# Four-layer graph network with edge-biased attention over 96 nodes

A Trainium2 kernel in raw Bass, and a series of changes to it. Each change is traced through the code, then its result is given.

The sync queue streams 34 weight chunks into a six-slot `raw` ring. Scalar rounds each chunk into `w_hi`, vector writes the remainder into `w_lo` (both rings have five slots), and tensor multiplies three high and low products; the chunks in `WHOLE` are used straight from `raw`. Between the chunks, scalar and vector evacuate PSUM, add biases and form the operands, pool builds edge codes and masks, and tensor also computes adjacency matrices and attention. Order between engines is by explicit semaphores: `raw_in` for weight loads, `hi_done` and `lo_done` counted two per split chunk, `chunk_used` counted one per chunk other than `C_W1`, `consts` for pool's constants, and named events for the rest.

## The inputs

The reference program's inputs, by name, type and shape:

~~~text
x: float32 [96, 1024]
src: int32 [1536]
dst: int32 [1536]
edge_type_5: int32 [1536]
edge_weight: float32 [1536]
L0_gnn_edge_type_weights: float32 [4]
L0_gnn_wq: float32 [1024, 1024]
L0_gnn_bq: float32 [1024]
L0_gnn_wk: float32 [1024, 1024]
L0_gnn_bk: float32 [1024]
L0_gnn_wv: float32 [1024, 1024]
L0_gnn_bv: float32 [1024]
L0_gnn_wiq: float32 [1024, 1024]
L0_gnn_biq: float32 [1024]
L0_gnn_wik: float32 [1024, 1024]
L0_gnn_bik: float32 [1024]
L0_gnn_wiv: float32 [1024, 1024]
L0_gnn_biv: float32 [1024]
L0_gnn_wo: float32 [1024, 1024]
L0_gnn_bo: float32 [1024]
L1_gnn_bias: float32 [1024]
L2_gnn_W: float32 [1024, 1024]
L2_gnn_b: float32 [1024]
L3_gnn_W1: float32 [1024, 256]
L3_gnn_b1: float32 [256]
L3_gnn_W2: float32 [256, 1024]
L3_gnn_b2: float32 [1024]
~~~

## The kernel

This version passes the check below.

~~~python
from contextlib import ExitStack
import concourse.bass as bass
from concourse import mybir
N = 96
D = 1024
H = 16
DH = D // H
MID = 256
E = 1536
P = 128
KT = D // P
EC = E // P
HALF = 512
ETYPES = 4
EPS = 1e-5
SCALE = DH ** -0.5
NEG = 1.0e30
TPC = 2
CW = TPC * D
LAYERS = ["q", "k", "v", "iq", "ik", "iv", "o", "W"]
CPL = KT // TPC
C_W1 = len(LAYERS) * CPL
C_W2 = C_W1 + 1
NCHUNK = C_W2 + 1
WHOLE = {0, 1, 2, 22}
SPLIT = [c for c in range(NCHUNK) if c not in WHOLE]
RAW_RING = 6
SPLIT_RING = 5
WARM_UP = 12
KEEP_BUSY = (8, 9, 9)
def gnn_kernel(nc, x, weights, bias_t, bias_rows, b1_row, edge_cols, edge_w, edge_rows, type_w, out):
    f32, f32r, bf16, i32 = (mybir.dt.float32, mybir.dt.float32r, mybir.dt.bfloat16, mybir.dt.int32)
    ALU = mybir.AluOpType
    ACT = mybir.ActivationFunctionType
    AX = mybir.AxisListType
    ctx = ExitStack()
    with ctx:
        def sb(name, shape, dt=f32):
            return ctx.enter_context(nc.sbuf_tensor(name, shape, dt))
        def sem(name):
            return ctx.enter_context(nc.semaphore(name))
        raw = sb("raw", [P, RAW_RING, CW])
        w_hi = sb("w_hi", [P, SPLIT_RING, CW], f32r)
        w_lo = sb("w_lo", [P, SPLIT_RING, CW], f32r)
        set_a, set_b, set_c = ((sb(f"{n}_hi", [P, KT, N], f32r), sb(f"{n}_lo", [P, KT, N], f32r))
                               for n in ("set_a", "set_b", "set_c"))
        parts_of = {"h": set_a, "v": set_a, "ag": set_a, "q": set_b, "attn": set_b, "ah3": set_b,
                    "k": set_c, "ah2": set_c}
        h_t = sb("h_t", [P, KT, N])
        z_t = sb("z_t", [P, KT, N])
        xa = sb("xa", [N, D])
        xb = sb("xb", [N, D])
        u = sb("u", [N, D])
        y_sb = sb("y_sb", [N, D])
        arena = sb("arena", [P, 4096])
        onehot = arena[:, :].bitcast(bf16)
        dst_oh = onehot[:, 0:2304].rearrange("p (c a n) -> p c a n", c=EC, a=2)
        src_oh = onehot[:, 2304:6912].rearrange("p (c a n) -> p c a n", c=EC, a=4)
        probs = arena[0:N, 0:1536].rearrange("p (h m) -> p h m", h=H)
        q2t = arena[:, 1536:2304].rearrange("p (k n) -> p k n", k=KT)
        k2t = arena[:, 2304:3072].rearrange("p (k n) -> p k n", k=KT)
        probs_t = arena[0:N, 1536:3072].rearrange("p (h m) -> p h m", h=H)
        v2 = arena[0:N, 3072:4096]
        b_l2 = arena[0:N, 0:D]
        b2_tile = arena[0:N, 3072:4096]
        bt = sb("bt", [P, 6, KT])
        b1 = sb("b1", [1, MID])
        ecol_i = sb("ecol_i", [P, 3, EC], i32)
        ecol = sb("ecol", [P, 3, EC])
        ew = sb("ew", [P, EC])
        ew_parts = sb("ew_parts", [P, 3, EC], bf16)
        ew_rest = sb("ew_rest", [P, 2, EC])
        erow_i = sb("erow_i", [2, E], i32)
        erow = y_sb[0:2, :].bitcast(bf16)[:, 0:E]
        coef = sb("coef", [2, P], bf16)
        cell = sb("cell", [P, EC])
        later = sb("later", [P, P], bf16)
        junk = z_t[:].rearrange("p k n -> p (k n)").bitcast(bf16)
        n_later = sb("n_later", [P, EC])
        digit = sb("digit", [P, EC])
        tw = sb("tw", [P, ETYPES])
        spa = sb("spa", [P, ETYPES])
        spb = sb("spb", [P, ETYPES])
        sp = sb("sp", [P, ETYPES])
        code = sb("code", [P, EC])
        vtmp = sb("vtmp", [P, EC])
        vtmp2 = sb("vtmp2", [P, EC])
        iota_i = sb("iota_i", [P, N], i32)
        iota = sb("iota", [P, N])
        ident = sb("ident", [P, P])
        ones = sb("ones", [P, N])
        eps_t = sb("eps_t", [P, 1])
        table = sb("table", [P, 1])
        stats = sb("stats", [N, 4, 4, 6])
        mv = sb("mv", [N, 4, 2])
        std = sb("std", [N, 4])
        rstd = sb("rstd", [N, 4])
        cnt = sb("cnt", [N, 2, N])
        deg = sb("deg", [N, 2])
        dsq = sb("dsq", [N, 2])
        dinv = sb("dinv", [N, 2])
        half_a = sb("half_a", [N, 2, N])
        a2t = sb("a2t", [N, N])
        a3t = sb("a3t", [N, N])
        a_s = sb("a_s", [N, N])
        a2_sum = sb("a2_sum", [N, 1])
        w96t = sb("w96t", [N, N])
        mask = sb("mask", [N, N])
        cls = sb("cls", [N, N])
        cls_i = sb("cls_i", [N, N], i32)
        mtmp = sb("mtmp", [N, N])
        nmx = sb("nmx", [N, H])
        sm = sb("sm", [N, H])
        rs = sb("rs", [N, H])
        u1t = sb("u1t", [N, N])
        hid = y_sb[:, 0:MID]
        ps = ctx.enter_context(nc.psum_tensor("ps", [P, 8, HALF], f32))
        def place(h):
            return 4 * (2 * (h // 8) + h % 2) + h % 8 // 2
        def y_ps(i):
            return ps[0:N, 2 * i:2 * i + 2, :]
        PARTS = [(0, MID, MID + HALF), (1, MID + HALF, D), (2, 0, MID)]
        SL = [slice(a, b) for _, a, b in PARTS]
        def part_ps(i):
            bank, a, b = PARTS[i]
            return ps[0:N, bank, 0:b - a]
        raw_in = [sem(f"raw_in{i}") for i in range(RAW_RING)]
        hi_done = sem("hi_done")
        lo_done = sem("lo_done")
        chunk_used = sem("chunk_used")
        consts = sem("consts")
        S = {}
        def ev(name):
            if name not in S:
                S[name] = sem(name)
            return S[name]
        y_slot = {"q": 0, "k": 1, "v": 0, "iq": 1, "ik": 0, "iv": 1}
        block = ctx.enter_context(nc.Block())
        def raw_slot(c):
            return c % RAW_RING
        def wait_raw(eng, c):
            eng.wait_ge(raw_in[raw_slot(c)], 16 * (c // RAW_RING + 1))
        def split_index(c):
            return SPLIT.index(c)
        def columns(tile):
            return slice(0, CW) if tile is None else slice(tile * D, (tile + 1) * D)
        tr_order = ["q", "k", "v", "iq", "ik"]
        bias_of = {"q": 0, "k": 1, "v": 2, "iq": 3, "ik": 4}
        NCONST = 5 + EC
        @block.sync
        def _(sp_):
            sp_.dma_start(xa[:], x).then_inc(ev("x_in"), 16)
            for c in range(NCHUNK):
                old = c - RAW_RING
                if old >= 0:
                    if old in WHOLE:
                        sp_.wait_ge(chunk_used, old + 1)
                    else:
                        sp_.wait_ge(lo_done, TPC * (split_index(old) + 1))
                sp_.dma_start(raw[:, raw_slot(c), :], weights[c]).then_inc(raw_in[raw_slot(c)], 16)
                if c == 25:
                    sp_.wait_ge(ev("tr_h"), 2)
                    sp_.dma_start(u[:], bias_rows[0:1, :].partition_broadcast(N)).then_inc(ev("bo_in"), 16)
                if c == 27:
                    sp_.wait_ge(ev("tr_ik"), 2)
                    sp_.dma_start(y_sb[:], bias_rows[1:2, :].partition_broadcast(N)).then_inc(ev("l1b_in"), 16)
                if c == 29:
                    sp_.wait_ge(ev("probs_tr"), 4)
                    sp_.dma_start(b_l2, bias_rows[2:3, :].partition_broadcast(N)).then_inc(ev("l2b_in"), 16)
                if c == 31:
                    sp_.wait_ge(ev("attn_mm"), 4)
                    sp_.dma_start(b2_tile, bias_rows[3:4, :].partition_broadcast(N)).then_inc(ev("b2_in"), 16)
            sp_.wait_ge(ev("result"), 2)
            sp_.dma_start(out[:, MID:D], xa[:, MID:D]).then_inc(ev("stored0"), 16)
            sp_.wait_ge(ev("stored0"), 16)
        @block.gpsimd
        def _(pool):
            pool.iota(iota_i[:], pattern=[[1, N]], base=0, channel_multiplier=0).then_inc(consts, 1)
            pool.memset(ident[:], 0.0).then_inc(consts, 1)
            pool.memset(later[:], 1.0).then_inc(consts, 1)
            pool.wait_ge(consts, 3)
            pool.affine_select(out=ident[:], in_=ident[:], compare_op=ALU.not_equal, fill=1.0, base=0,
                               pattern=[[-1, P]], channel_multiplier=1).then_inc(consts, 1)
            pool.affine_select(out=later[:], in_=later[:], compare_op=ALU.is_gt, fill=0.0, base=0,
                               pattern=[[1, P]], channel_multiplier=-1).then_inc(consts, 1)
            for c in range(EC):
                pool.memset(digit[:, c:c + 1], 16.0 ** c).then_inc(consts, 1)
            pool.wait_ge(ev("ecol_f"), 1)
            step = ev("code_step")
            steps = [0]
            def chained(ins):
                steps[0] += 1
                ins.then_inc(step, 1)
                pool.wait_ge(step, steps[0])
            for t in range(ETYPES + 1):
                k = (t - 1) % ETYPES
                dst = code if t == 0 else vtmp
                chained(pool.tensor_scalar(dst[:], ecol[:, 2, :], float(t), 2.0 ** k, ALU.is_equal, ALU.mult))
                if t:
                    chained(pool.tensor_tensor(code[:], code[:], vtmp[:], ALU.add))
            pool.wait_ge(consts, NCONST)
            chained(pool.tensor_tensor(code[:], code[:], digit[:], ALU.mult))
            pool.wait_ge(ev("ew_in"), 16)
            chained(pool.tensor_copy(ew_parts[:, 0, :], ew[:]))
            chained(pool.tensor_tensor(ew_rest[:, 0, :], ew[:], ew_parts[:, 0, :], ALU.subtract))
            chained(pool.tensor_copy(ew_parts[:, 1, :], ew_rest[:, 0, :]))
            chained(pool.tensor_tensor(ew_rest[:, 1, :], ew_rest[:, 0, :], ew_parts[:, 1, :], ALU.subtract))
            chained(pool.tensor_copy(ew_parts[:, 2, :], ew_rest[:, 1, :]))
            pool.wait_ge(ev("onehots"), 2)
            for i in range(3):
                pool.tensor_tensor(src_oh[:, :, 1 + i, :], src_oh[:, :, 0, :],
                                   ew_parts[:, i, :].unsqueeze(2).broadcast_to((P, EC, N)),
                                   ALU.mult).then_inc(ev("edge_rows"), 1)
            pool.wait_ge(ev("last"), 1)
            chained(pool.tensor_tensor(code[:], code[:], n_later[:], ALU.mult))
            pool.tensor_tensor(dst_oh[:, :, 1, :], dst_oh[:, :, 0, :],
                               code[:].unsqueeze(2).broadcast_to((P, EC, N)), ALU.mult).then_inc(ev("edge_rows"), 1)
            pool.wait_ge(ev("present"), 1)
            pool.wait_ge(ev("classes"), 1)
            chained(pool.tensor_copy(cls[:], cls_i[:]))
            chained(pool.tensor_scalar(mask[:], mask[:], 1.0, NEG, ALU.subtract, ALU.mult))
            pool.wait_ge(ev("softplus"), 1)
            for j in range(ETYPES):
                k = (j + 1) % ETYPES
                chained(pool.tensor_scalar(mtmp[:], cls[:], float(j), sp[0:N, k:k + 1], ALU.is_equal, ALU.mult))
                last = pool.tensor_tensor(mask[:], mask[:], mtmp[:], ALU.add)
                if j < ETYPES - 1:
                    chained(last)
            last.then_inc(ev("mask"), 1)
            for b in range(4):
                pool.wait_ge(ev("row_sum"), b + 1)
                pool.tensor_tensor(probs[:, 4 * b:4 * b + 4, :], probs[:, 4 * b:4 * b + 4, :],
                                   rs[:, 4 * b:4 * b + 4].unsqueeze(2).broadcast_to((N, 4, N)),
                                   ALU.mult).then_inc(ev("normalized"), 1)
            pool.wait_ge(ev("bo_in"), 16)
            pool.tensor_tensor(xa[:], xa[:], u[:], ALU.add).then_inc(ev("x_bo"), 1)
            pool.wait_ge(ev("l2b_in"), 16)
            pool.wait_ge(ev("a2_sum"), 1)
            pool.tensor_tensor(b_l2, b_l2, a2_sum[:].broadcast_to((N, D)), ALU.mult).then_inc(ev("l2b_rows"), 1)
            pool.wait_ge(ev("l1b_in"), 16)
            for i in range(2):
                pool.wait_ge(ev("stats1"), i + 1)
                pool.tensor_tensor(xa[:, SL[i]], xa[:, SL[i]], y_sb[:, SL[i]], ALU.add).then_inc(ev("x2_part"), 1)
            pool.wait_ge(ev("l2b_rows"), 1)
            pool.wait_ge(ev("x2"), 1)
            pool.tensor_tensor(xb[:], xa[:], b_l2, ALU.add).then_inc(ev("x2_b"), 1)
            pool.wait_ge(ev("b2_in"), 16)
            pool.wait_ge(ev("x3"), 1)
            pool.tensor_tensor(xa[:], xb[:], b2_tile, ALU.add).then_inc(ev("x3_b"), 1)
        @block.scalar
        def _(act):
            act.wait_ge(ev("eps"), 1)
            act.activation(table[:], eps_t[:], ACT.Sqrt).then_inc(ev("tables"), 1)
            act.dma_start(ecol_i[:], edge_cols).then_inc(ev("ecol_in"), 16)
            act.dma_start(erow_i[:], edge_rows).then_inc(ev("row_in"), 16)
            act.dma_start(tw[:], type_w).then_inc(ev("tw_in"), 16)
            act.dma_start(ew[:], edge_w).then_inc(ev("ew_in"), 16)
            act.dma_start(bt[:], bias_t).then_inc(ev("bt_in"), 16)
            act.dma_start(b1[:], b1_row).then_inc(ev("b1_in"), 16)
            def split(c, tile=None):
                if c in WHOLE:
                    return
                i = split_index(c)
                wait_raw(act, c)
                if i >= SPLIT_RING:
                    act.wait_ge(chunk_used, SPLIT[i - SPLIT_RING] + 1)
                s = columns(tile)
                act.activation(w_hi[:, i % SPLIT_RING, s], raw[:, raw_slot(c), s], ACT.Copy)\
                   .then_inc(hi_done, TPC if tile is None else 1)
            def evacuate(name):
                act.wait_ge(chunk_used, CPL * (LAYERS.index(name) + 1))
                i = tr_order.index(name)
                if i:
                    act.wait_ge(ev(f"tr_{tr_order[i - 1]}"), 2)
                for hf in range(2):
                    act.activation(y_sb[:, hf * HALF:(hf + 1) * HALF], y_ps(y_slot[name])[:, hf, :],
                                   ACT.Copy).then_inc(ev(f"y_{name}"), 1)
            def leading(name, src, per):
                for b in range(KT // per):
                    act.wait_ge(ev(f"{name}_t"), b + 1)
                    s = slice(per * b, per * b + per)
                    act.activation(parts_of[name][0][:, s, :], src[:, s, :], ACT.Copy).then_inc(ev(f"{name}_h"), 1)
            def leading_ps(name, tiles, per):
                for b in range(tiles // per):
                    act.wait_ge(ev(f"{name}_mm"), b + 1)
                    act.activation(parts_of[name][0][:, per * b:per * (b + 1), :],
                                   ps[:, 4 + b, 0:per * N].rearrange("p (k n) -> p k n", k=per),
                                   ACT.Copy).then_inc(ev(f"{name}_h"), 1)
            def root(i):
                act.wait_ge(ev(f"mv{i}"), 1)
                act.activation(std[:, i:i + 1], mv[:, i, 1:2], ACT.Sqrt, bias=eps_t[0:N, :]).then_inc(ev(f"std{i}"), 1)
            root(0)
            act.wait_ge(ev("row_in"), 16)
            act.activation(erow, erow_i[:], ACT.Copy).then_inc(ev("erow"), 1)
            act.wait_ge(ev("tr_h"), 2)
            act.wait_ge(ev("h_t"), 1)
            act.activation(h_t[:, 4:8, :], ps[:, 3, 0:4 * N].rearrange("p (k n) -> p k n", k=4),
                           ACT.Copy).then_inc(ev("h_t"), 1)
            leading("h", h_t, 4)
            act.wait_ge(ev("neg_abs"), 1)
            act.activation(spb[:], spa[:], ACT.Exp).then_inc(ev("sp_exp"), 1)
            act.wait_ge(ev("sp_exp"), 1)
            act.activation(sp[:], spb[:], ACT.Ln, bias=1.0).then_inc(ev("sp_ln"), 1)
            for c in range(3, 6):
                for tile in range(TPC):
                    split(c, tile)
            evacuate("q")
            for c in range(6, 8):
                for tile in range(TPC):
                    split(c, tile)
            split(8)
            leading("q", z_t, 4)
            split(9)
            evacuate("k")
            split(10)
            split(11)
            leading("k", z_t, 4)
            for c in range(12, 15):
                split(c)
            evacuate("v")
            split(15)
            split(16)
            act.wait_ge(ev("deg"), 2)
            act.activation(dsq[:], deg[:], ACT.Sqrt).then_inc(ev("dsq"), 1)
            act.wait_ge(chunk_used, 3 * CPL)
            leading("v", z_t, 4)
            split(17)
            split(18)
            evacuate("iq")
            for c in range(19, 21):
                split(c)
            split(21)
            evacuate("ik")
            act.wait_ge(ev("tables"), 1)
            act.activation(table[:], eps_t[:], ACT.Exp).then_inc(ev("tables"), 1)
            split(23)
            for b in range(4):
                if b == 2:
                    split(24)
                act.wait_ge(ev("row_max"), b + 1)
                for k in range(4):
                    h = 4 * b + k
                    last = act.activation(probs[:, h, :], probs[:, h, :], ACT.Exp, bias=nmx[:, h:h + 1], scale=-1.0,
                                          accum_out=sm[:, h:h + 1])
                last.then_inc(ev("exps"), 1)
            split(25, 0)
            for b in range(4):
                if b == 2:
                    split(25, 1)
                act.wait_ge(ev("probs_tr"), b + 1)
                act.activation(probs_t[:, 4 * b:4 * b + 4, :], ps[0:N, 4 + b, 0:4 * N].rearrange("p (h m) -> p h m", h=4),
                               ACT.Copy).then_inc(ev("probs_t"), 1)
            split(26, 0)
            leading("attn", z_t, 2)
            split(26, 1)
            split(27)
            split(28)
            act.wait_ge(ev("tables"), 2)
            act.activation(table[:], eps_t[:], ACT.Sqrt).then_inc(ev("tables"), 1)
            split(29)
            split(30)
            root(1)
            split(31)
            root(2)
            leading_ps("ah2", KT, 2)
            split(32)
            split(33)
            root(3)
            leading_ps("ah3", KT, 2)
            act.wait_ge(ev("hid_mm"), 1)
            for k in range(2):
                s = slice(k * P, (k + 1) * P)
                act.activation(hid[:, s], ps[0:N, 3, s], ACT.Relu).then_inc(ev("hid"), 1)
            leading_ps("ag", 2, 1)
            act.wait_ge(ev("result"), 3)
            act.dma_start(out[:, 0:MID], xa[:, 0:MID]).then_inc(ev("stored1"), 16)
            act.wait_ge(ev("stored1"), 16)
        @block.vector
        def _(dve):
            done = sem("dve_chain")
            chain = [0]
            def link(ins):
                chain[0] += 1
                ins.then_inc(done, 1)
                dve.wait_ge(done, chain[0])
            def split(c, tile=None):
                if c in WHOLE:
                    return
                i = split_index(c)
                dve.wait_ge(hi_done, TPC * i + (TPC if tile is None else tile + 1))
                s = columns(tile)
                dve.tensor_tensor(w_lo[:, i % SPLIT_RING, s], raw[:, raw_slot(c), s],
                                  w_hi[:, i % SPLIT_RING, s].bitcast(f32), ALU.subtract)\
                   .then_inc(lo_done, TPC if tile is None else 1)
            def add_bias(name, dst, banks):
                for b in range(2):
                    dve.wait_ge(ev(f"tr_{name}"), b + 1)
                    dve.tensor_tensor(dst[:, 4 * b:4 * b + 4, :],
                                      ps[:, banks[b], 0:4 * N].rearrange("p (k n) -> p k n", k=4),
                                      bt[:, bias_of[name], 4 * b:4 * b + 4].unsqueeze(2).broadcast_to((P, 4, N)),
                                      ALU.add).then_inc(ev(f"{name}_t"), 1)
            def rest(name, src, per, blocks):
                for b in blocks:
                    dve.wait_ge(ev(f"{name}_h"), b + 1)
                    s = slice(per * b, per * b + per)
                    hi, lo = parts_of[name]
                    dve.tensor_tensor(lo[:, s, :], src[:, s, :], hi[:, s, :].bitcast(f32),
                                      ALU.subtract).then_inc(ev(f"{name}_l"), 1)
            def rest_ps(name, tiles, per):
                for b in range(tiles // per):
                    s = slice(per * b, per * (b + 1))
                    hi, lo = parts_of[name]
                    dve.wait_ge(ev(f"{name}_h"), b + 1)
                    dve.tensor_tensor(lo[:, s, :], ps[:, 4 + b, 0:per * N].rearrange("p (k n) -> p k n", k=per),
                                      hi[:, s, :].bitcast(f32), ALU.subtract).then_inc(ev(f"{name}_l"), 1)
            def bn(i, seg, xt):
                return dve.bn_stats(stats[:, i, seg, :], xt)
            def aggregate(i, nseg):
                dve.bn_aggr(mv[:, i, :], stats[:, i, 0:nseg, :]).then_inc(ev(f"mv{i}"), 1)
            def reciprocal_std(i):
                dve.wait_ge(ev(f"std{i}"), 1)
                link(dve.reciprocal(rstd[:, i:i + 1], std[:, i:i + 1]))
            dve.memset(eps_t[:], EPS).then_inc(ev("eps"), 1)
            dve.memset(ones[:], 1.0).then_inc(ev("ones"), 1)
            link(dve.memset(coef[:], 1.0))
            dve.memset(coef[0:1, :], float(N)).then_inc(ev("coef"), 1)
            dve.wait_ge(ev("x_in"), 16)
            link(bn(0, 0, xa[:, 0:HALF]))
            link(bn(0, 1, xa[:, HALF:D]))
            aggregate(0, 2)
            dve.wait_ge(consts, 1)
            link(dve.tensor_copy(iota[:], iota_i[:]))
            dve.wait_ge(ev("mv0"), 1)
            for hf in range(2):
                s = slice(hf * HALF, (hf + 1) * HALF)
                if hf:
                    reciprocal_std(0)
                    dve.wait_ge(consts, 5)
                    dve.tensor_scalar(a_s[:], ident[0:N, 0:N], rstd[:, 0:1], None, ALU.mult).then_inc(ev("scale0"), 1)
                dve.tensor_scalar(u[:, s], xa[:, s], mv[:, 0, 0:1], 0.0, ALU.subtract, ALU.max).then_inc(ev("h0"), 1)
            dve.wait_ge(ev("ecol_in"), 16)
            dve.tensor_copy(ecol[:], ecol_i[:]).then_inc(ev("ecol_f"), 1)
            dve.wait_ge(ev("ecol_f"), 1)
            def one_hots(oh, k):
                dve.tensor_tensor(oh[:, :, 0, :], iota[:].unsqueeze(1).broadcast_to((P, EC, N)),
                                  ecol[:, k, :].unsqueeze(2).broadcast_to((P, EC, N)),
                                  ALU.is_equal).then_inc(ev("onehots"), 1)
            dve.wait_ge(ev("tr_h"), 1)
            dve.tensor_copy(h_t[:, 0:4, :], ps[:, 2, 0:4 * N].rearrange("p (k n) -> p k n", k=4)).then_inc(ev("h_t"), 1)
            one_hots(src_oh, 0)
            one_hots(dst_oh, 1)
            rest("h", h_t, 4, range(2))
            dve.wait_ge(ev("tw_in"), 16)
            link(dve.tensor_scalar(spa[:], tw[:], -1.0, None, ALU.mult))
            dve.tensor_tensor(spa[:], spa[:], tw[:], ALU.min).then_inc(ev("neg_abs"), 1)
            link(dve.tensor_scalar(vtmp2[:], ecol[:, 0, :], float(N), None, ALU.mult))
            link(dve.tensor_tensor(cell[:], vtmp2[:], ecol[:, 1, :], ALU.add))
            dve.wait_ge(ev("cells"), 1)
            dve.wait_ge(consts, NCONST)
            cells_ps = ps[:, 5:8, :].rearrange("p b n -> p (b n)")
            for c in range(EC):
                s = slice(P * c, P * c + P)
                dve.scalar_tensor_tensor(out=junk[:, s], in0=cells_ps[:, s], scalar=cell[:, c:c + 1], in1=later[:],
                                         op0=ALU.is_equal, op1=ALU.mult, accum_out=n_later[:, c:c + 1])\
                   .then_inc(ev("counted"), 1)
                if c == 5:
                    split(2)
            dve.wait_ge(ev("counted"), EC)
            dve.tensor_scalar(n_later[:], n_later[:], 0.0, None, ALU.is_equal).then_inc(ev("last"), 1)
            for c in range(3, 8):
                for tile in range(TPC):
                    split(c, tile)
            dve.wait_ge(ev("bt_in"), 16)
            add_bias("q", z_t, (4, 7))
            split(8)
            rest("q", z_t, 4, range(2))
            split(9)
            split(10)
            dve.wait_ge(ev("graph_mm"), 2)
            dve.tensor_tensor(cnt[:, 0, :], ps[0:N, 5, 0:N], ident[0:N, 0:N], ALU.add).then_inc(ev("cnt0"), 1)
            link(dve.scalar_tensor_tensor(out=cls[:], in0=ident[0:N, 0:N], scalar=0.5, in1=ps[0:N, 5, N:2 * N],
                                          op0=ALU.mult, op1=ALU.max))
            dve.tensor_scalar(mask[:], cls[:], 0.0, None, ALU.is_gt).then_inc(ev("present"), 1)
            dve.tensor_scalar(cls_i[:], cls[:].bitcast(i32), 23, 3, ALU.logical_shift_right, ALU.bitwise_and)\
               .then_inc(ev("classes"), 1)
            dve.tensor_copy(w96t[:], ps[0:N, 6, 0:N]).then_inc(ev("w96t"), 1)
            dve.wait_ge(ev("cnt0"), 1)
            dve.tensor_reduce(deg[:, 0:1], cnt[:, 0, :], AX.X, ALU.add).then_inc(ev("deg"), 1)
            add_bias("k", z_t, (4, 7))
            split(11)
            rest("k", z_t, 4, range(2))
            split(12)
            split(13)
            split(14)
            dve.wait_ge(ev("cnt_tr"), 1)
            link(dve.tensor_copy(cnt[:, 1, :], ps[0:N, 5, 2 * N:3 * N]))
            dve.tensor_reduce(deg[:, 1:2], cnt[:, 1, :], AX.X, ALU.add).then_inc(ev("deg"), 1)
            add_bias("v", z_t, (4, 7))
            split(15)
            split(16)
            rest("v", z_t, 4, range(2))
            dve.wait_ge(ev("dsq"), 1)
            link(dve.reciprocal(dinv[:], dsq[:]))
            for i in range(2):
                dve.tensor_scalar(half_a[:, i, :], cnt[:, i, :], dinv[:, i:i + 1], None,
                                  ALU.mult).then_inc(ev("half_a"), 1)
            dve.wait_ge(ev("sp_ln"), 1)
            link(dve.tensor_scalar(spa[:], tw[:], 0.0, None, ALU.max))
            dve.tensor_tensor(sp[:], sp[:], spa[:], ALU.add).then_inc(ev("softplus"), 1)
            split(17)
            split(18)
            add_bias("iq", q2t, (4, 5))
            split(19)
            dve.wait_ge(ev("half_tr"), 2)
            dve.tensor_scalar(a2t[:], ps[0:N, 7, 0:N], dinv[:, 0:1], None, ALU.mult).then_inc(ev("adjacency"), 1)
            dve.tensor_scalar(a3t[:], ps[0:N, 7, N:2 * N], dinv[:, 1:2], None, ALU.mult).then_inc(ev("adjacency"), 1)
            split(20)
            split(21)
            add_bias("ik", k2t, (6, 7))
            dve.wait_ge(ev("mask"), 1)
            def row_maximum(b):
                s = slice(4 * b, 4 * b + 4)
                dve.wait_ge(ev("scores"), b + 1)
                link(dve.scalar_tensor_tensor(out=probs[:, s, :],
                                              in0=ps[0:N, 4 + b, 0:4 * N].rearrange("p (h m) -> p h m", h=4),
                                              scalar=-SCALE, in1=mask[:].unsqueeze(1).broadcast_to((N, 4, N)),
                                              op0=ALU.mult, op1=ALU.subtract))
                dve.tensor_reduce(nmx[:, s], probs[:, s, :], AX.X, ALU.min).then_inc(ev("row_max"), 1)
            def reciprocal_sum(b):
                s = slice(4 * b, 4 * b + 4)
                dve.wait_ge(ev("exps"), b + 1)
                dve.reciprocal(rs[:, s], sm[:, s]).then_inc(ev("row_sum"), 1)
            row_maximum(0)
            row_maximum(1)
            split(23)
            reciprocal_sum(0)
            reciprocal_sum(1)
            row_maximum(2)
            row_maximum(3)
            split(24)
            reciprocal_sum(2)
            reciprocal_sum(3)
            dve.wait_ge(ev("iv_half"), 1)
            dve.tensor_copy(v2[:, 0:HALF], y_ps(y_slot["iv"])[:, 0, :]).then_inc(ev("v2a"), 1)
            split(25, 0)
            dve.wait_ge(ev("iv_half"), 2)
            dve.tensor_copy(v2[:, HALF:D], y_ps(y_slot["iv"])[:, 1, :]).then_inc(ev("v2b"), 1)
            split(25, 1)
            for b in range(4):
                s = slice(2 * b, 2 * b + 2)
                dve.wait_ge(ev("attn_mm"), b + 1)
                dve.tensor_tensor(z_t[:, s, :], ps[:, 4 + b, 0:2 * N].rearrange("p (k n) -> p k n", k=2),
                                  bt[:, 5, s].unsqueeze(2).broadcast_to((P, 2, N)), ALU.add).then_inc(ev("attn_t"), 1)
                if b:
                    rest("attn", z_t, 2, [b - 1])
            rest("attn", z_t, 2, [3])
            split(26, 0)
            split(26, 1)
            split(27)
            dve.wait_ge(ev("row_mm"), 1)
            dve.tensor_copy(a2_sum[:], ps[0:N, 3, 0:1]).then_inc(ev("a2_sum"), 1)
            split(28)
            dve.wait_ge(ev("x_bo"), 1)
            for i in range(3):
                dve.wait_ge(ev("o_part"), i + 1)
                link(dve.tensor_tensor(xa[:, SL[i]], part_ps(i), xa[:, SL[i]], ALU.add))
                bn(1, i, xa[:, SL[i]]).then_inc(ev("stats1"), 1)
            dve.wait_ge(ev("stats1"), 3)
            aggregate(1, 3)
            dve.wait_ge(ev("mv1"), 1)
            dve.tensor_scalar(u[:, 0:N], xa[:, 0:N], mv[:, 1, 0:1], 0.0, ALU.subtract, ALU.max).then_inc(ev("u1"), 1)
            dve.wait_ge(ev("u1"), 1)
            dve.wait_ge(ev("l1b_in"), 16)
            link(dve.tensor_tensor(xa[:, SL[2]], xa[:, SL[2]], y_sb[:, SL[2]], ALU.add))
            for i in range(2):
                dve.wait_ge(ev("x2_part"), i + 1)
                bn(2, i, xa[:, SL[i]])
                if i == 0:
                    dve.wait_ge(ev("tr_u1"), 1)
                    dve.tensor_copy(u1t[:], ps[0:N, 4, 0:N]).then_inc(ev("u1t"), 1)
            reciprocal_std(1)
            dve.wait_ge(ev("l1_mm"), 1)
            dve.scalar_tensor_tensor(out=xa[:, 0:N], in0=ps[0:N, 5, 0:N], scalar=rstd[:, 1:2], in1=xa[:, 0:N],
                                     op0=ALU.mult, op1=ALU.add).then_inc(ev("x2"), 1)
            dve.wait_ge(ev("x2"), 1)
            link(bn(2, 2, xa[:, SL[2]]))
            def norm_and_scale(i, xt, at, key):
                aggregate(i, 3)
                dve.wait_ge(ev(f"mv{i}"), 1)
                for hf in range(2):
                    s = slice(hf * HALF, (hf + 1) * HALF)
                    if hf:
                        reciprocal_std(i)
                        dve.tensor_scalar(a_s[:], at[:], rstd[:, i:i + 1], None, ALU.mult).then_inc(ev(f"as_{key}"), 1)
                    dve.tensor_scalar(u[:, s], xt[:, s], mv[:, i, 0:1], 0.0, ALU.subtract, ALU.max)\
                       .then_inc(ev(f"u_{key}"), 1)
            norm_and_scale(2, xa[:], a2t, "ah2")
            split(29, 0)
            rest_ps("ah2", KT, 2)
            split(29, 1)
            for c in range(30, 33):
                split(c)
            dve.wait_ge(ev("x2_b"), 1)
            for i in range(3):
                dve.wait_ge(ev("W_part"), i + 1)
                x3 = dve.tensor_tensor(xb[:, SL[i]], part_ps(i), xb[:, SL[i]], ALU.add)
                if i == 2:
                    x3.then_inc(ev("x3"), 1)
                    dve.wait_ge(ev("x3"), 1)
                else:
                    link(x3)
                link(bn(3, i, xb[:, SL[i]]))
            norm_and_scale(3, xb, a3t, "ah3")
            rest_ps("ah3", KT, 2)
            split(33)
            rest_ps("ag", 2, 1)
            dve.wait_ge(ev("x3_b"), 1)
            for i in range(3):
                dve.wait_ge(ev("W2_part"), i + 1)
                dve.tensor_tensor(xa[:, SL[i]], part_ps(i), xa[:, SL[i]], ALU.add).then_inc(ev("result"), 1)
        @block.tensor
        def _(pe):
            def mm(o, l, r, start, stop):
                return pe.matmul(o, l, r, start=start, stop=stop)
            whole_of = {"h": h_t, "v": z_t, "attn": z_t}
            def wait_split(c, tile):
                if c not in WHOLE:
                    pe.wait_ge(lo_done, TPC * split_index(c) + tile + 1)
            def operands(c, z):
                if c in WHOLE:
                    wait_raw(pe, c)
                    return [(whole_of[z], raw[:, raw_slot(c), :].rearrange("p (t n) -> p t n", t=TPC))]
                i = split_index(c)
                hi = w_hi[:, i % SPLIT_RING, :].rearrange("p (t n) -> p t n", t=TPC)
                lo = w_lo[:, i % SPLIT_RING, :].rearrange("p (t n) -> p t n", t=TPC)
                zh, zl = parts_of[z]
                return [(zh, hi), (zh, lo), (zl, hi)]
            def chunk(name, c, z, tiles=range(TPC)):
                pairs = operands(c, z)
                for t in tiles:
                    wait_split(c, t)
                    kt = TPC * (c % CPL) + t
                    for pi, (zp, w) in enumerate(pairs):
                        for hf in range(2):
                            last = mm(y_ps(y_slot[name])[:, hf, :], zp[:, kt, :], w[:, t, hf * HALF:(hf + 1) * HALF],
                                      kt == 0 and pi == 0, kt == KT - 1 and pi == len(pairs) - 1)
                if TPC - 1 in tiles:
                    last.then_inc(chunk_used, 1)
            def last_chunks(chunks, kt0, z, outs, part_done, first=False, between=None,
                            z_ready=None):
                pairs = [operands(c, z) for c in chunks]
                for oi, (acc, a, b) in enumerate(outs):
                    for ci, c in enumerate(chunks):
                        for t in range(TPC):
                            if oi == 0:
                                wait_split(c, t)
                                if z_ready:
                                    pe.wait_ge(z_ready, t + 1)
                            kt = kt0 + TPC * ci + t
                            for pi, (zp, w) in enumerate(pairs[ci]):
                                stop = c == chunks[-1] and t == TPC - 1 and pi == len(pairs[ci]) - 1
                                last = mm(acc, zp[:, kt, :], w[:, t, a:b], first and ci == 0 and t == 0 and pi == 0, stop)
                        if oi == len(outs) - 1 and c != chunks[-1]:
                            last.then_inc(chunk_used, 1)
                    last.then_inc(part_done, 1)
                    if oi == 0 and between:
                        between()
                pe.wait_ge(part_done, len(outs))
                pe.nop().then_inc(chunk_used, 1)
            def transposes(name, banks):
                for b in range(2):
                    pe.wait_ge(ev(f"y_{name}"), b + 1)
                    for k in range(4):
                        kt = 4 * b + k
                        last = pe.transpose(ps[:, banks[b], k * N:(k + 1) * N], y_sb[:, kt * P:(kt + 1) * P],
                                            ident[0:N, 0:N])
                    last.then_inc(ev(f"tr_{name}"), 1)
            def keep_busy(n):
                for _ in range(n):
                    mm(ps[:, 6, 0:P], ident[:], ident[:], True, True)
            pe.wait_ge(consts, 5)
            keep_busy(WARM_UP)
            pe.wait_ge(ev("scale0"), 1)
            for b in range(2):
                pe.wait_ge(ev("h0"), b + 1)
                for k in range(4):
                    kt = 4 * b + k
                    last = mm(ps[:, 2 + b, k * N:(k + 1) * N], u[:, kt * P:(kt + 1) * P], a_s[:], True, True)
                last.then_inc(ev("tr_h"), 1)
            pe.wait_ge(ev("h_t"), 1)
            chunk("q", 0, "h", (0,))
            pe.wait_ge(ev("coef"), 1)
            pe.wait_ge(ev("erow"), 1)
            for b in range(3):
                last = mm(ps[:, 5 + b, :], coef[:], erow[:, b * HALF:(b + 1) * HALF], True, True)
            last.then_inc(ev("cells"), 1)
            chunk("q", 0, "h", (1,))
            pe.wait_ge(ev("h_t"), 2)
            pe.wait_ge(ev("h_l"), 2)
            for c in range(1, 4):
                chunk("q", c, "h")
            chunk("k", 4, "h")
            transposes("q", (4, 7))
            for c in range(5, 8):
                chunk("k", c, "h")
            pe.wait_ge(ev("edge_rows"), 4)
            for c in range(EC):
                last = mm(ps[0:N, 5, 0:2 * N], src_oh[:, c, 0, :], dst_oh[:, c, :, :].rearrange("p a n -> p (a n)"),
                          c == 0, c == EC - 1)
            last.then_inc(ev("graph_mm"), 1)
            for c in range(EC):
                for i in range(3):
                    last = mm(ps[0:N, 6, 0:N], dst_oh[:, c, 0, :], src_oh[:, c, 1 + i, :],
                              c == 0 and i == 0, c == EC - 1 and i == 2)
            last.then_inc(ev("graph_mm"), 1)
            pe.wait_ge(ev("y_q"), 2)
            chunk("v", 8, "h")
            pe.wait_ge(ev("q_t"), 2)
            transposes("k", (4, 7))
            for c in range(9, 12):
                chunk("v", c, "h")
            pe.wait_ge(ev("q_l"), 2)
            pe.wait_ge(ev("y_k"), 2)
            chunk("iq", 12, "q")
            pe.wait_ge(ev("cnt0"), 1)
            pe.transpose(ps[0:N, 5, 2 * N:3 * N], cnt[:, 0, :], ident[0:N, 0:N]).then_inc(ev("cnt_tr"), 1)
            pe.wait_ge(ev("k_t"), 2)
            transposes("v", (4, 7))
            for c in range(13, 16):
                chunk("iq", c, "q")
            pe.wait_ge(ev("k_l"), 2)
            pe.wait_ge(ev("y_v"), 2)
            chunk("ik", 16, "k")
            pe.wait_ge(ev("v_t"), 2)
            pe.wait_ge(ev("deg"), 2)
            transposes("iq", (4, 5))
            chunk("ik", 17, "k")
            pe.wait_ge(ev("half_a"), 2)
            for i in range(2):
                pe.transpose(ps[0:N, 7, i * N:(i + 1) * N], half_a[:, i, :], ident[0:N, 0:N]).then_inc(ev("half_tr"), 1)
            for c in range(18, 20):
                chunk("ik", c, "k")
            pe.wait_ge(ev("v_l"), 2)
            pe.wait_ge(ev("y_iq"), 2)
            chunk("iv", 20, "v", (0,))
            pe.wait_ge(ev("w96t"), 1)
            pe.wait_ge(ev("adjacency"), 2)
            transposes("ik", (6, 7))
            chunk("iv", 20, "v", (1,))
            pe.wait_ge(ev("iq_t"), 2)
            pe.wait_ge(ev("ik_t"), 2)
            for pair in range(2):
                for k in range(4):
                    for odd in range(2):
                        kt = 4 * pair + k
                        r = slice(DH * odd, DH * odd + DH)
                        last = mm(ps[0:N, 4 + 2 * pair + odd, k * N:(k + 1) * N], q2t[r, kt, :], k2t[r, kt, :], True, True)
                        if k == 3:
                            last.then_inc(ev("scores"), 1)
            chunk("iv", 21, "v")
            def transpose_probs(banks):
                for b in banks:
                    pe.wait_ge(ev("normalized"), b + 1)
                    for k in range(4):
                        last = pe.transpose(ps[0:N, 4 + b, k * N:(k + 1) * N], probs[:, 4 * b + k, :], ident[0:N, 0:N])
                    last.then_inc(ev("probs_tr"), 1)
            last_chunks([22, 23], 4, "v", [(y_ps(1)[:, hf, :], hf * HALF, (hf + 1) * HALF) for hf in range(2)],
                        ev("iv_half"), between=lambda: transpose_probs(range(2)))
            transpose_probs(range(2, 4))
            for b in range(4):
                pe.wait_ge(ev("v2b" if b >= 2 else "v2a"), 1)
                pe.wait_ge(ev("probs_t"), 2 * (b // 2) + 2)
                for k in range(4):
                    h = 4 * b + k
                    r = slice(DH * (h % 2), DH * (h % 2) + DH)
                    c0 = (k // 2) * N
                    last = mm(ps[r, 4 + b, c0:c0 + N], v2[:, h * DH:(h + 1) * DH], probs_t[:, place(h), :], True, True)
                last.then_inc(ev("attn_mm"), 1)
            def residual_layer(c0, z, blocks, part_done):
                for ci in range(CPL - 2):
                    pe.wait_ge(blocks, ci + 1)
                    pairs = operands(c0 + ci, z)
                    for t in range(TPC):
                        wait_split(c0 + ci, t)
                        kt = TPC * ci + t
                        for pi, (zp, w) in enumerate(pairs):
                            for i, (_, a, b) in enumerate(PARTS):
                                last = mm(part_ps(i), zp[:, kt, :], w[:, t, a:b], kt == 0 and pi == 0, False)
                    last.then_inc(chunk_used, 1)
                pe.wait_ge(blocks, CPL)
                last_chunks([c0 + 2, c0 + 3], 4, z, [(part_ps(i), a, b) for i, (_, a, b) in enumerate(PARTS)], part_done)
            pe.wait_ge(ev("ones"), 1)
            mm(ps[0:N, 3, 0:1], a2t[:], ones[0:N, 0:1], True, True).then_inc(ev("row_mm"), 1)
            residual_layer(6 * CPL, "attn", ev("attn_l"), ev("o_part"))
            keep_busy(KEEP_BUSY[0])
            pe.wait_ge(ev("u1"), 1)
            pe.transpose(ps[0:N, 4, 0:N], u[:, 0:N], ident[0:N, 0:N]).then_inc(ev("tr_u1"), 1)
            pe.wait_ge(ev("u1t"), 1)
            mm(ps[0:N, 5, 0:N], u1t[:], w96t[:], True, True).then_inc(ev("l1_mm"), 1)
            keep_busy(KEEP_BUSY[1])
            def aggregation(key):
                pe.wait_ge(ev(f"as_{key}"), 1)
                for b in range(4):
                    pe.wait_ge(ev(f"u_{key}"), b // 2 + 1)
                    for k in range(2):
                        kt = 2 * b + k
                        last = mm(ps[:, 4 + b, k * N:(k + 1) * N], u[:, kt * P:(kt + 1) * P], a_s[:], True, True)
                    last.then_inc(ev(f"{key}_mm"), 1)
            aggregation("ah2")
            residual_layer(7 * CPL, "ah2", ev("ah2_l"), ev("W_part"))
            pe.wait_ge(ev("b1_in"), 16)
            mm(ps[0:N, 3, 0:MID], ones[0:1, :], b1[:], True, False)
            keep_busy(KEEP_BUSY[2])
            aggregation("ah3")
            i = split_index(C_W1)
            hi_z, lo_z = parts_of["ah3"]
            for kt in range(KT):
                if kt % 4 == 0:
                    wait_split(C_W1, kt // 4)
                if kt % 2 == 0:
                    pe.wait_ge(ev("ah3_l"), kt // 2 + 1)
                s = slice(kt * MID, (kt + 1) * MID)
                hi, lo = w_hi[:, i % SPLIT_RING, s], w_lo[:, i % SPLIT_RING, s]
                mm(ps[0:N, 3, 0:MID], hi_z[:, kt, :], hi, False, False)
                mm(ps[0:N, 3, 0:MID], hi_z[:, kt, :], lo, False, False)
                last = mm(ps[0:N, 3, 0:MID], lo_z[:, kt, :], hi, False, kt == KT - 1)
            last.then_inc(ev("hid_mm"), 1)
            for k in range(2):
                pe.wait_ge(ev("hid"), k + 1)
                mm(ps[:, 4 + k, 0:N], hid[:, k * P:(k + 1) * P], a3t[:], True, True).then_inc(ev("ag_mm"), 1)
            last_chunks([C_W2], 0, "ag", [(part_ps(i), a, b) for i, (_, a, b) in enumerate(PARTS)], ev("W2_part"),
                        first=True, z_ready=ev("ag_l"))
def kernel(**inputs):
    import numpy as np
    import concourse.bacc as bacc
    from concourse.bass_utils import run_bass_kernel_spmd
    a = {k: np.asarray(v) for k, v in inputs.items()}
    def chunks(w_kn):
        k, n = w_kn.shape
        return w_kn.reshape(k // (TPC * P), TPC, P, n).transpose(0, 2, 1, 3).reshape(-1, P, TPC * n)
    full = ["L0_gnn_wq", "L0_gnn_wk", "L0_gnn_wv", "L0_gnn_wiq", "L0_gnn_wik", "L0_gnn_wiv", "L0_gnn_wo", "L2_gnn_W"]
    w1 = a["L3_gnn_W1"].reshape(KT, P, MID).transpose(1, 0, 2).reshape(1, P, CW)
    weights = np.ascontiguousarray(np.concatenate([chunks(a[n].T) for n in full] + [w1, chunks(a["L3_gnn_W2"])]))
    cols = ["L0_gnn_bq", "L0_gnn_bk", "L0_gnn_bv", "L0_gnn_biq", "L0_gnn_bik", "L0_gnn_biv"]
    bias_t = np.ascontiguousarray(np.stack([a[n].reshape(KT, P).T for n in cols], axis=1))
    bias_rows = np.stack([a[n] for n in ("L0_gnn_bo", "L1_gnn_bias", "L2_gnn_b", "L3_gnn_b2")])
    edge_cols = np.ascontiguousarray(np.stack([a[n].reshape(EC, P).T for n in ("src", "dst", "edge_type_5")], axis=1))
    arrays = {
        "x": a["x"], "weights": weights, "bias_t": bias_t, "bias_rows": bias_rows, "b1_row": a["L3_gnn_b1"].reshape(1, MID), "edge_cols": edge_cols,
        "edge_w": np.ascontiguousarray(a["edge_weight"].reshape(EC, P).T),
        "edge_rows": np.ascontiguousarray(np.stack([a["src"], a["dst"]])),
        "type_w": np.ascontiguousarray(np.broadcast_to(a["L0_gnn_edge_type_weights"], (P, ETYPES))),
    }
    nc = bacc.Bacc("TRN2", target_bir_lowering=False, num_devices=1)
    aps = [nc.dram_tensor(n, v.shape, mybir.dt.from_np(v.dtype), kind="ExternalInput").ap() for n, v in arrays.items()]
    out = nc.dram_tensor("out", (N, D), mybir.dt.float32, kind="ExternalOutput").ap()
    gnn_kernel(nc, *aps, out)
    r = run_bass_kernel_spmd(nc, [arrays], core_ids=[0])
    return r.results[0]["out"]
~~~

## The check

Each version is built for the chip and then run in the instruction-level simulator with its race detector on. The run must end, and the outputs must be finite and agree with the reference within bounds. A version can fail by a data race (a PSUM bank conflict among them), a semaphore race, a deadlock, NaN or inf, wrong values, a read of memory that it has not written, or a refusal by the build. The simulator fills memory that was never written with NaN and refuses most reads of bytes that still belong to an earlier tile.

## Change 1, to the kernel above

~~~diff
--- before.py
+++ after.py
@@ -149,7 +149,9 @@
         NCONST = 5 + EC
         @block.sync
         def _(sp_):
-            sp_.dma_start(xa[:], x).then_inc(ev("x_in"), 16)
+            for hf in range(2):
+                s = slice(hf * HALF, (hf + 1) * HALF)
+                sp_.dma_start(xa[:, s], x[:, s]).then_inc(ev(f"x_in{hf}"), 16)
             for c in range(NCHUNK):
                 old = c - RAW_RING
                 if old >= 0:
@@ -158,7 +160,7 @@
                     else:
                         sp_.wait_ge(lo_done, TPC * (split_index(old) + 1))
                 sp_.dma_start(raw[:, raw_slot(c), :], weights[c]).then_inc(raw_in[raw_slot(c)], 16)
-                if c == 25:
+                if c == 23:
                     sp_.wait_ge(ev("tr_h"), 2)
                     sp_.dma_start(u[:], bias_rows[0:1, :].partition_broadcast(N)).then_inc(ev("bo_in"), 16)
                 if c == 27:
@@ -301,15 +303,15 @@
             act.activation(spb[:], spa[:], ACT.Exp).then_inc(ev("sp_exp"), 1)
             act.wait_ge(ev("sp_exp"), 1)
             act.activation(sp[:], spb[:], ACT.Ln, bias=1.0).then_inc(ev("sp_ln"), 1)
-            for c in range(3, 6):
-                for tile in range(TPC):
-                    split(c, tile)
+            split(2)
+            split(3)
+            split(4)
+            split(5)
             evacuate("q")
-            for c in range(6, 8):
-                for tile in range(TPC):
-                    split(c, tile)
+            split(6)
+            split(7)
+            leading("q", z_t, 4)
             split(8)
-            leading("q", z_t, 4)
             split(9)
             evacuate("k")
             split(10)
@@ -319,13 +321,12 @@
                 split(c)
             evacuate("v")
             split(15)
-            split(16)
             act.wait_ge(ev("deg"), 2)
             act.activation(dsq[:], deg[:], ACT.Sqrt).then_inc(ev("dsq"), 1)
             act.wait_ge(chunk_used, 3 * CPL)
             leading("v", z_t, 4)
-            split(17)
-            split(18)
+            for c in range(16, 19):
+                split(c)
             evacuate("iq")
             for c in range(19, 21):
                 split(c)
@@ -424,9 +425,9 @@
             dve.memset(ones[:], 1.0).then_inc(ev("ones"), 1)
             link(dve.memset(coef[:], 1.0))
             dve.memset(coef[0:1, :], float(N)).then_inc(ev("coef"), 1)
-            dve.wait_ge(ev("x_in"), 16)
-            link(bn(0, 0, xa[:, 0:HALF]))
-            link(bn(0, 1, xa[:, HALF:D]))
+            for hf in range(2):
+                dve.wait_ge(ev(f"x_in{hf}"), 16)
+                link(bn(0, hf, xa[:, hf * HALF:(hf + 1) * HALF]))
             aggregate(0, 2)
             dve.wait_ge(consts, 1)
             link(dve.tensor_copy(iota[:], iota_i[:]))
@@ -497,7 +498,6 @@
             dve.tensor_reduce(deg[:, 1:2], cnt[:, 1, :], AX.X, ALU.add).then_inc(ev("deg"), 1)
             add_bias("v", z_t, (4, 7))
             split(15)
-            split(16)
             rest("v", z_t, 4, range(2))
             dve.wait_ge(ev("dsq"), 1)
             link(dve.reciprocal(dinv[:], dsq[:]))
@@ -507,8 +507,8 @@
             dve.wait_ge(ev("sp_ln"), 1)
             link(dve.tensor_scalar(spa[:], tw[:], 0.0, None, ALU.max))
             dve.tensor_tensor(sp[:], sp[:], spa[:], ALU.add).then_inc(ev("softplus"), 1)
-            split(17)
-            split(18)
+            for c in range(16, 19):
+                split(c)
             add_bias("iq", q2t, (4, 5))
             split(19)
             dve.wait_ge(ev("half_tr"), 2)
~~~

The change loads `xa` in two halves on `x_in0` and `x_in1`, issues the `u` bias load after chunk 23, splits early chunks whole on scalar, and moves `split(16)` behind the "v" work on both engines. Two things are to be checked: whether every reader of `xa` is ordered after both half loads, and whether scalar, vector and tensor can all advance through `split(16)` and `leading("v", z_t, 4)`.

The sync block writes columns 0:512 of `xa` under `x_in0` and 512:1024 under `x_in1`. Vector waits for each before the matching `bn`, so both waits stand in front of `aggregate(0, 2)` and of the `tensor_scalar` that forms `u`. Pool touches `xa` only after `bo_in`, whose load waits for `tr_h` at 2; tensor raises that from `u` after vector's `h0`. Every reader follows the half loads whose columns it reads.

Scalar's `split(2)` returns at once, since 2 is in `WHOLE`. Chunks 3 to 7 bring `hi_done` to 10, which meets vector's per-tile waits 1 to 10. `leading("q", z_t, 4)` needs `q_t`, which vector raises before its `split(8)`.

Before chunk 16, scalar waits for `deg` at 2, `chunk_used` at 12 and `v_t` at 2. Tensor supplies `cnt_tr` and `tr_v` after chunk 12, and vector raises `deg` and `v_t` ahead of its `split(15)`. Scalar's `leading` then gives `v_h`, vector finishes `rest`, and `hi_done` reaches 28 for chunk 16. Tensor first needs that chunk behind chunk 15, so every wait can be met.

Verdict: it passes the check.

Result: the version passed the check.

## Change 2, to the kernel above

~~~diff
--- before.py
+++ after.py
@@ -22,7 +22,7 @@
 C_W1 = len(LAYERS) * CPL
 C_W2 = C_W1 + 1
 NCHUNK = C_W2 + 1
-WHOLE = {0, 1, 2, 22}
+WHOLE = {0, 1, 22}
 SPLIT = [c for c in range(NCHUNK) if c not in WHOLE]
 RAW_RING = 6
 SPLIT_RING = 5
@@ -158,7 +158,7 @@
                     else:
                         sp_.wait_ge(lo_done, TPC * (split_index(old) + 1))
                 sp_.dma_start(raw[:, raw_slot(c), :], weights[c]).then_inc(raw_in[raw_slot(c)], 16)
-                if c == 25:
+                if c == 23:
                     sp_.wait_ge(ev("tr_h"), 2)
                     sp_.dma_start(u[:], bias_rows[0:1, :].partition_broadcast(N)).then_inc(ev("bo_in"), 16)
                 if c == 27:
@@ -255,8 +255,6 @@
             act.dma_start(erow_i[:], edge_rows).then_inc(ev("row_in"), 16)
             act.dma_start(tw[:], type_w).then_inc(ev("tw_in"), 16)
             act.dma_start(ew[:], edge_w).then_inc(ev("ew_in"), 16)
-            act.dma_start(bt[:], bias_t).then_inc(ev("bt_in"), 16)
-            act.dma_start(b1[:], b1_row).then_inc(ev("b1_in"), 16)
             def split(c, tile=None):
                 if c in WHOLE:
                     return
@@ -290,6 +288,8 @@
                 act.wait_ge(ev(f"mv{i}"), 1)
                 act.activation(std[:, i:i + 1], mv[:, i, 1:2], ACT.Sqrt, bias=eps_t[0:N, :]).then_inc(ev(f"std{i}"), 1)
             root(0)
+            act.dma_start(bt[:], bias_t).then_inc(ev("bt_in"), 16)
+            act.dma_start(b1[:], b1_row).then_inc(ev("b1_in"), 16)
             act.wait_ge(ev("row_in"), 16)
             act.activation(erow, erow_i[:], ACT.Copy).then_inc(ev("erow"), 1)
             act.wait_ge(ev("tr_h"), 2)
@@ -305,11 +305,10 @@
                 for tile in range(TPC):
                     split(c, tile)
             evacuate("q")
-            for c in range(6, 8):
-                for tile in range(TPC):
-                    split(c, tile)
+            split(6)
+            split(7)
+            leading("q", z_t, 4)
             split(8)
-            leading("q", z_t, 4)
             split(9)
             evacuate("k")
             split(10)
@@ -319,13 +318,12 @@
                 split(c)
             evacuate("v")
             split(15)
-            split(16)
             act.wait_ge(ev("deg"), 2)
             act.activation(dsq[:], deg[:], ACT.Sqrt).then_inc(ev("dsq"), 1)
             act.wait_ge(chunk_used, 3 * CPL)
             leading("v", z_t, 4)
-            split(17)
-            split(18)
+            for c in range(16, 19):
+                split(c)
             evacuate("iq")
             for c in range(19, 21):
                 split(c)
@@ -467,13 +465,15 @@
                     split(2)
             dve.wait_ge(ev("counted"), EC)
             dve.tensor_scalar(n_later[:], n_later[:], 0.0, None, ALU.is_equal).then_inc(ev("last"), 1)
-            for c in range(3, 8):
+            for c in range(3, 6):
                 for tile in range(TPC):
                     split(c, tile)
+            split(6)
             dve.wait_ge(ev("bt_in"), 16)
             add_bias("q", z_t, (4, 7))
+            split(7)
+            rest("q", z_t, 4, range(2))
             split(8)
-            rest("q", z_t, 4, range(2))
             split(9)
             split(10)
             dve.wait_ge(ev("graph_mm"), 2)
@@ -497,7 +497,6 @@
             dve.tensor_reduce(deg[:, 1:2], cnt[:, 1, :], AX.X, ALU.add).then_inc(ev("deg"), 1)
             add_bias("v", z_t, (4, 7))
             split(15)
-            split(16)
             rest("v", z_t, 4, range(2))
             dve.wait_ge(ev("dsq"), 1)
             link(dve.reciprocal(dinv[:], dsq[:]))
@@ -507,8 +506,8 @@
             dve.wait_ge(ev("sp_ln"), 1)
             link(dve.tensor_scalar(spa[:], tw[:], 0.0, None, ALU.max))
             dve.tensor_tensor(sp[:], sp[:], spa[:], ALU.add).then_inc(ev("softplus"), 1)
-            split(17)
-            split(18)
+            for c in range(16, 19):
+                split(c)
             add_bias("iq", q2t, (4, 5))
             split(19)
             dve.wait_ge(ev("half_tr"), 2)
~~~

The change removes chunk 2 from `WHOLE`, issues the `bt` and `b1` loads after `root(0)` and the `u` load after chunk 23, and reorders several splits. Two things are to be checked: whether chunk 2's slot in `w_hi` is written and counted in `hi_done` before vector's `split(2)` reads it, and whether `bt` has landed before `add_bias` reads it.

With 2 out of `WHOLE`, `SPLIT` begins at 2, so `split_index(2)` is 0 and chunk 3 has index 1. Vector's `split(2)`, in the counting loop at `c == 5`, no longer returns; it waits for `hi_done` at 2 and reads slot 0 of `w_hi`. Scalar never splits chunk 2. Its first call is for chunk 3, whose two tiles go to slot 1 and bring `hi_done` to 2, so vector goes ahead.

Slot 0 is next due for chunk 7, index 5, where scalar waits for `chunk_used` at 3. Tensor's chunk 2 needs `lo_done` from this very `split(2)`, so slot 0 is still unwritten when vector subtracts it. Scalar's count also stays 2 short for every later split on vector, but this split is vector's first.

The `bt` load is issued once, behind `root(0)`, which waits only for `mv0`. Vector waits for `bt_in` at 16 before `add_bias("q", z_t, (4, 7))`, so that place holds. The version reads unwritten memory in `w_hi`.

Verdict: it reads memory that it has not written, or goes out of bounds.

Result: the version read memory that it had not written, or went out of bounds.

~~~text
RuntimeError: Attempt to read data for sbuf tensor w_hi (id: 7) accessed memory that's uninitialized
~~~

## Change 3, on top of change 1

~~~diff
--- before.py
+++ after.py
@@ -149,9 +149,7 @@
         NCONST = 5 + EC
         @block.sync
         def _(sp_):
-            for hf in range(2):
-                s = slice(hf * HALF, (hf + 1) * HALF)
-                sp_.dma_start(xa[:, s], x[:, s]).then_inc(ev(f"x_in{hf}"), 16)
+            sp_.dma_start(xa[:], x).then_inc(ev("x_in"), 16)
             for c in range(NCHUNK):
                 old = c - RAW_RING
                 if old >= 0:
@@ -255,10 +253,6 @@
             act.activation(table[:], eps_t[:], ACT.Sqrt).then_inc(ev("tables"), 1)
             act.dma_start(ecol_i[:], edge_cols).then_inc(ev("ecol_in"), 16)
             act.dma_start(erow_i[:], edge_rows).then_inc(ev("row_in"), 16)
-            act.dma_start(tw[:], type_w).then_inc(ev("tw_in"), 16)
-            act.dma_start(ew[:], edge_w).then_inc(ev("ew_in"), 16)
-            act.dma_start(bt[:], bias_t).then_inc(ev("bt_in"), 16)
-            act.dma_start(b1[:], b1_row).then_inc(ev("b1_in"), 16)
             def split(c, tile=None):
                 if c in WHOLE:
                     return
@@ -292,6 +286,10 @@
                 act.wait_ge(ev(f"mv{i}"), 1)
                 act.activation(std[:, i:i + 1], mv[:, i, 1:2], ACT.Sqrt, bias=eps_t[0:N, :]).then_inc(ev(f"std{i}"), 1)
             root(0)
+            act.dma_start(tw[:], type_w).then_inc(ev("tw_in"), 16)
+            act.dma_start(ew[:], edge_w).then_inc(ev("ew_in"), 16)
+            act.dma_start(bt[:], bias_t).then_inc(ev("bt_in"), 16)
+            act.dma_start(b1[:], b1_row).then_inc(ev("b1_in"), 16)
             act.wait_ge(ev("row_in"), 16)
             act.activation(erow, erow_i[:], ACT.Copy).then_inc(ev("erow"), 1)
             act.wait_ge(ev("tr_h"), 2)
@@ -425,9 +423,9 @@
             dve.memset(ones[:], 1.0).then_inc(ev("ones"), 1)
             link(dve.memset(coef[:], 1.0))
             dve.memset(coef[0:1, :], float(N)).then_inc(ev("coef"), 1)
-            for hf in range(2):
-                dve.wait_ge(ev(f"x_in{hf}"), 16)
-                link(bn(0, hf, xa[:, hf * HALF:(hf + 1) * HALF]))
+            dve.wait_ge(ev("x_in"), 16)
+            link(bn(0, 0, xa[:, 0:HALF]))
+            link(bn(0, 1, xa[:, HALF:D]))
             aggregate(0, 2)
             dve.wait_ge(consts, 1)
             link(dve.tensor_copy(iota[:], iota_i[:]))
@@ -468,13 +466,13 @@
                     split(2)
             dve.wait_ge(ev("counted"), EC)
             dve.tensor_scalar(n_later[:], n_later[:], 0.0, None, ALU.is_equal).then_inc(ev("last"), 1)
-            for c in range(3, 8):
-                for tile in range(TPC):
-                    split(c, tile)
+            for c in range(3, 7):
+                split(c)
             dve.wait_ge(ev("bt_in"), 16)
             add_bias("q", z_t, (4, 7))
+            split(7)
+            rest("q", z_t, 4, range(2))
             split(8)
-            rest("q", z_t, 4, range(2))
             split(9)
             split(10)
             dve.wait_ge(ev("graph_mm"), 2)
~~~

The change loads `xa` in one transfer again, moves the `tw`, `ew`, `bt` and `b1` loads behind `root(0)`, and has vector split chunks 3 to 6 whole, with 7 and 8 around `rest("q", ...)`. Two things are to be checked: whether nothing `root(0)` waits for depends on the moved loads, and whether scalar's and vector's split orders let `q_t`, `q_h`, `hi_done` and `lo_done` all advance.

`root(0)` waits for `mv0`, which vector raises in `aggregate(0, 2)`. Up to there vector waits only for `x_in` and its own chain, and scalar only for `eps`; sync issues the single `xa` load first. The moved loads are each issued once, with readers waiting for 16 on `tw_in`, `ew_in`, `bt_in` and `b1_in`. Scalar's wait for `neg_abs`, which needs `tw`, stands behind the load of `tw`. Nothing ahead of the loads depends on them.

Scalar splits 3, 4 and 5, so `hi_done` is 6; vector's waits for 2, 4 and 6 pass and `lo_done` becomes 6. Tensor can finish chunks 3 and 4, so `evacuate("q")` runs, and scalar splits 6 and 7: `hi_done` is 10. Vector's `split(6)` needs 8, then `add_bias` follows `tr_q` and raises `q_t`. Vector's `split(7)` needs 10, supplied before scalar enters `leading`; that needs only `q_t` and gives `q_h` for `rest`. Chunk 8 needs `chunk_used` at 4, which `evacuate("q")` has already seen. Both engines split in rising order, so all four counts advance.

Verdict: it passes the check.

Result: the version passed the check.

## Change 4, on top of change 3

~~~diff
--- before.py
+++ after.py
@@ -158,7 +158,7 @@
                     else:
                         sp_.wait_ge(lo_done, TPC * (split_index(old) + 1))
                 sp_.dma_start(raw[:, raw_slot(c), :], weights[c]).then_inc(raw_in[raw_slot(c)], 16)
-                if c == 23:
+                if c == 25:
                     sp_.wait_ge(ev("tr_h"), 2)
                     sp_.dma_start(u[:], bias_rows[0:1, :].partition_broadcast(N)).then_inc(ev("bo_in"), 16)
                 if c == 27:
@@ -253,6 +253,8 @@
             act.activation(table[:], eps_t[:], ACT.Sqrt).then_inc(ev("tables"), 1)
             act.dma_start(ecol_i[:], edge_cols).then_inc(ev("ecol_in"), 16)
             act.dma_start(erow_i[:], edge_rows).then_inc(ev("row_in"), 16)
+            act.dma_start(tw[:], type_w).then_inc(ev("tw_in"), 16)
+            act.dma_start(ew[:], edge_w).then_inc(ev("ew_in"), 16)
             def split(c, tile=None):
                 if c in WHOLE:
                     return
@@ -286,8 +288,6 @@
                 act.wait_ge(ev(f"mv{i}"), 1)
                 act.activation(std[:, i:i + 1], mv[:, i, 1:2], ACT.Sqrt, bias=eps_t[0:N, :]).then_inc(ev(f"std{i}"), 1)
             root(0)
-            act.dma_start(tw[:], type_w).then_inc(ev("tw_in"), 16)
-            act.dma_start(ew[:], edge_w).then_inc(ev("ew_in"), 16)
             act.dma_start(bt[:], bias_t).then_inc(ev("bt_in"), 16)
             act.dma_start(b1[:], b1_row).then_inc(ev("b1_in"), 16)
             act.wait_ge(ev("row_in"), 16)
@@ -301,10 +301,9 @@
             act.activation(spb[:], spa[:], ACT.Exp).then_inc(ev("sp_exp"), 1)
             act.wait_ge(ev("sp_exp"), 1)
             act.activation(sp[:], spb[:], ACT.Ln, bias=1.0).then_inc(ev("sp_ln"), 1)
-            split(2)
-            split(3)
-            split(4)
-            split(5)
+            for c in range(3, 6):
+                for tile in range(TPC):
+                    split(c, tile)
             evacuate("q")
             split(6)
             split(7)
@@ -466,8 +465,10 @@
                     split(2)
             dve.wait_ge(ev("counted"), EC)
             dve.tensor_scalar(n_later[:], n_later[:], 0.0, None, ALU.is_equal).then_inc(ev("last"), 1)
-            for c in range(3, 7):
-                split(c)
+            for c in range(3, 6):
+                for tile in range(TPC):
+                    split(c, tile)
+            split(6)
             dve.wait_ge(ev("bt_in"), 16)
             add_bias("q", z_t, (4, 7))
             split(7)
~~~

The change issues the `u` bias load after chunk 25, moves the `tw` and `ew` loads ahead of `root(0)`, and splits chunks 3 to 5 by tile on scalar and vector. Two things are to be checked: whether the `hi_done` and `lo_done` counts match the tiles each wait stands for, and whether the load into `u` falls after its earlier readers and before pool's `bo_in` wait needs it.

Scalar calls `split(c, tile)` for chunks 3, 4 and 5 with one increment per tile, so `hi_done` climbs from 1 to 6. Vector waits for `TPC * i + tile + 1`, the same 1 to 6, and subtracts only that tile's 1024 columns. It raises `lo_done` once per tile, as tensor's `wait_split` counts. Chunks 6 and 7 are split whole on both engines, adding 2 each against waits of 8 and 10. Scalar reaches chunk 6 after `evacuate("q")`, which needs chunk 3 and so `lo_done` at 2, which vector can raise once `hi_done` is 2. The counts match, and `tw` and `ew` are still loaded once each.

Vector writes `u` under `h0`, and tensor reads it in eight matmuls. Matmuls complete in program order, so `tr_h` at 2 covers all eight, and sync waits for that in front of the load. Reaching `c == 25` needs `lo_done` at 34, for chunk 19; vector's splits up to there wait for nothing that follows `bo_in`. Pool reads `u` after `bo_in` at 16, and vector writes `u` next only after `x_bo`. The load falls between its neighbours.

Verdict: it passes the check.

Result: the version passed the check.

## Change 5, to the kernel above

~~~diff
--- before.py
+++ after.py
@@ -158,7 +158,7 @@
                     else:
                         sp_.wait_ge(lo_done, TPC * (split_index(old) + 1))
                 sp_.dma_start(raw[:, raw_slot(c), :], weights[c]).then_inc(raw_in[raw_slot(c)], 16)
-                if c == 25:
+                if c == 23:
                     sp_.wait_ge(ev("tr_h"), 2)
                     sp_.dma_start(u[:], bias_rows[0:1, :].partition_broadcast(N)).then_inc(ev("bo_in"), 16)
                 if c == 27:
@@ -319,13 +319,12 @@
                 split(c)
             evacuate("v")
             split(15)
-            split(16)
             act.wait_ge(ev("deg"), 2)
             act.activation(dsq[:], deg[:], ACT.Sqrt).then_inc(ev("dsq"), 1)
             act.wait_ge(chunk_used, 3 * CPL)
             leading("v", z_t, 4)
-            split(17)
-            split(18)
+            for c in range(16, 19):
+                split(c)
             evacuate("iq")
             for c in range(19, 21):
                 split(c)
@@ -497,7 +496,6 @@
             dve.tensor_reduce(deg[:, 1:2], cnt[:, 1, :], AX.X, ALU.add).then_inc(ev("deg"), 1)
             add_bias("v", z_t, (4, 7))
             split(15)
-            split(16)
             rest("v", z_t, 4, range(2))
             dve.wait_ge(ev("dsq"), 1)
             link(dve.reciprocal(dinv[:], dsq[:]))
@@ -507,8 +505,8 @@
             dve.wait_ge(ev("sp_ln"), 1)
             link(dve.tensor_scalar(spa[:], tw[:], 0.0, None, ALU.max))
             dve.tensor_tensor(sp[:], sp[:], spa[:], ALU.add).then_inc(ev("softplus"), 1)
-            split(17)
-            split(18)
+            for c in range(16, 19):
+                split(c)
             add_bias("iq", q2t, (4, 5))
             split(19)
             dve.wait_ge(ev("half_tr"), 2)
~~~

The change issues the `u` bias load after chunk 23 instead of 25 and moves `split(16)` to just before `split(17)` on both scalar and vector. Two things are to be checked: whether every earlier reader of `u` has finished before the load writes it, and whether the waits on `deg`, `v_t` and `v_h` can be met before chunk 16 is split.

Vector writes `u` under `h0`, and tensor reads it in eight matmuls against `a_s`. The last of each four raises `tr_h`; the TensorE page of the Trainium skill says that matmuls complete in program order, so `tr_h` at 2 covers all eight reads. Sync waits for 2 directly before the load. Reaching `c == 23` needs `lo_done` at 30, for chunk 17, and no work up to there waits for `bo_in`. Pool's read of `u` waits for `bo_in` at 16.

The second `deg` increment follows `cnt_tr`, which tensor issues after chunk 12. `v_t` follows `tr_v`, transposed from what `evacuate("v")` wrote before scalar's `split(15)`. Vector raises both ahead of its own `split(15)`. Scalar then passes `deg`, `chunk_used` at 12 and `v_t`, and `leading` raises `v_h` for vector's `rest`.

Both engines next take 16, 17 and 18, with `hi_done` at 28, 30 and 32. Scalar's slots need `chunk_used` at 12, 13 and 14, all given before tensor reaches `chunk("ik", 16, "k")`. Every wait is met without chunk 16.

Verdict: it passes the check.

Result: the version passed the check.
